# A change to a kernel

A Trainium2 kernel in raw Bass. Each change is traced through the code before it is run; then its result is given, and at the end why.

## The reference

~~~python
import numpy as np
import jax
import jax.numpy as jnp
def _softmax(x, axis=-1):
    return jax.nn.softmax(x, axis=axis)
def _gelu(x):
    return jax.nn.gelu(x, approximate=True)
def _silu(x):
    return jax.nn.silu(x)
def _sigmoid(x):
    return jax.nn.sigmoid(x)
def _layernorm(x, axis=-1, eps=1e-05):
    m = jnp.mean(x, axis=axis, keepdims=True)
    v = jnp.var(x, axis=axis, keepdims=True)
    return (x - m) / jnp.sqrt(v + eps)
def _scatter_add(tgt, idx, src, axis=0):
    return tgt.at[idx].add(src)
def _segment_sum(src, seg, n):
    return jax.ops.segment_sum(src, seg, n)
kernel_name = 'mk_adj_preln_d1_adj_r2_899471'
def setup_inputs(seed: int=0):
    np.random.seed(seed)
    _w = jnp.asarray
    def _rec_inputs():
        import jax
        import jax.numpy as jnp
        _gk = jax.random.key(seed)
        x = -0.0001071 + 1.001 * jax.random.normal(jax.random.fold_in(_gk, 1), (8, 1500, 64), jnp.float32)
        _a = jax.random.bernoulli(jax.random.fold_in(_gk, 2), 0.00266667, (8, 1500, 1500))
        _a = jnp.logical_or(_a, jnp.swapaxes(_a, -1, -2))
        _a = jnp.logical_or(_a, jnp.eye(1500, dtype=bool))
        _af = _a.astype(jnp.float32)
        adj = _af
        return (x, adj)
    x, adj = _rec_inputs()
    def _L0_gnn_setup():
        import jax, jax.numpy as jnp
        import numpy as np
        B, N, F = (2, 1500, 64)
        H, OUT, ATT = (4, 16, 16)
        DENSITY = 0.01
        key = jax.random.key(seed)
        ks = jax.random.split(key, 6)
        h = jax.random.normal(ks[0], (B, N, F), dtype=jnp.float32)
        a = (jax.random.uniform(ks[1], (B, N, N)) < DENSITY).astype(jnp.float32)
        glorot = lambda k, shape: jax.random.uniform(k, shape, jnp.float32, -1.0, 1.0) * jnp.sqrt(6.0 / (shape[-2] + shape[-1]))
        kernel = glorot(ks[2], (H, F, OUT))
        attention_kernel = glorot(ks[3], (H, F, ATT))
        attention_kernel_2 = glorot(ks[4], (H, F, ATT))
        bias = jax.random.normal(ks[5], (1, 1, H, OUT), dtype=jnp.float32) * 0.01
        return {'h': h, 'a': a, 'kernel': kernel, 'attention_kernel': attention_kernel, 'attention_kernel_2': attention_kernel_2, 'bias': bias}
    _L0_gnn_all = _L0_gnn_setup()
    _L0_gnn_in = {k: v for k, v in _L0_gnn_all.items() if k in ('kernel', 'attention_kernel', 'attention_kernel_2', 'bias')}
    del _L0_gnn_all
    return {'x': x, 'adj': adj, 'L0_gnn_kernel': _L0_gnn_in['kernel'], 'L0_gnn_attention_kernel': _L0_gnn_in['attention_kernel'], 'L0_gnn_attention_kernel_2': _L0_gnn_in['attention_kernel_2'], 'L0_gnn_bias': _L0_gnn_in['bias']}
def reference(x, adj, L0_gnn_kernel, L0_gnn_attention_kernel, L0_gnn_attention_kernel_2, L0_gnn_bias):
    import jax
    import jax.numpy as jnp
    def _L0_gnn_ref(h, a, kernel, attention_kernel, attention_kernel_2, bias):
        import jax, jax.numpy as jnp
        import numpy as np
        B, N, F = (2, 1500, 64)
        H, OUT, ATT = (4, 16, 16)
        DENSITY = 0.01
        feats = jnp.einsum('bnf,hfo->bhno', h, kernel)
        f_self = jnp.einsum('bnf,hfd->hbnd', h, attention_kernel)
        f_other = jnp.einsum('bnf,hfd->hbdn', h, attention_kernel_2)
        a_h = a[None]
        scores = jnp.einsum('hbnd,hbdm->hbnm', f_self, f_other)
        masked = a_h * scores
        masked = jnp.where(masked >= 0, masked, 0.2 * masked)
        masked = masked / jnp.sqrt(jnp.float32(ATT))
        masked = masked + jnp.where(a_h == 0, jnp.float32(-1000000000.0), jnp.float32(0.0))
        attn = jax.nn.softmax(masked, axis=-1)
        attn = attn * jnp.where(a_h == 0, jnp.float32(0.0), jnp.float32(1.0))
        attn = jnp.transpose(attn, (1, 0, 2, 3))
        node_features = jnp.einsum('bhnm,bhmo->bhno', attn, feats)
        node_features = node_features + jnp.transpose(bias, (0, 2, 1, 3))
        node_features = jax.nn.relu(node_features)
        node_features = jnp.transpose(node_features, (0, 2, 1, 3))
        return node_features.reshape(-1, N, H * OUT)
    h = jnp.maximum(_layernorm(x, axis=-1), 0.0)
    x = x + _L0_gnn_ref(h, adj, L0_gnn_kernel, L0_gnn_attention_kernel, L0_gnn_attention_kernel_2, L0_gnn_bias)
    return x
_drawn_inputs = setup_inputs
def setup_inputs(seed=0):
    import zlib
    import numpy as np
    out = dict(_drawn_inputs(seed))
    spreads = {}
    factors = {'L0_gnn_bias': 7.714}
    for name, (base, spread) in spreads.items():
        noise = np.random.default_rng([zlib.crc32(name.encode()), seed]).standard_normal(out[name].shape)
        drawn = base * np.exp(spread * noise) if base else spread * noise
        out[name] = jnp.asarray(drawn.astype(out[name].dtype))
    for name, factor in factors.items():
        out[name] = (out[name] * factor).astype(out[name].dtype)
    return out
~~~

## The kernel

This version passes the check below. Parts that the changes do not touch are left out, as marked.

~~~python
import numpy as np
B, N, F = 8, 1500, 64
H, D = 4, 16
P = 125
TILES = N // P
CHUNKS = 3
JT = TILES // CHUNKS
CN = JT * P
RING = 4
GROUPS = TILES // RING
UNITS = CHUNKS * TILES
PARTS = 6
KS = PARTS * D
SELF_PART = (0, 0, 0, 1, 1, 2)
OTHER_PART = (0, 1, 2, 0, 1, 0)
OC = D + 1
SLOPE = 0.2
EPS = 1e-5
BIG = float(2 ** 20)
TINY = 1e-30
SAFE = 192.0
BANK = 512
HEAD_STEPS = ("select", "adj", "leaky", "mask", "max", "negate", "keep", "recip", "scale")
TILE_STEPS = 1 + H * len(HEAD_STEPS) + 3
EARLY = 3
PLACED = 16 * 2 * PARTS
MASKED = 1e9
ACT_MASKS = (("steady", 0, 1), ("head", 0, 3), ("steady", 0, 3))
def gat_program(nc, x, adj, w_feat, w_self, w_other, bias, out):
    import concourse.bass as bass
    from concourse import mybir
    from contextlib import ExitStack
    f32, bf16, i32 = mybir.dt.float32, mybir.dt.bfloat16, mybir.dt.int32
    ALU, ACT, AX = mybir.AluOpType, mybir.ActivationFunctionType, mybir.AxisListType
    ds = bass.ds
    part_d = nc.dram_tensor("part_scratch", (2, H, D, 3, N), bf16, kind="Internal").ap()
# ... lines 37 to 40 left out
    with ctx:
        def sb(name, shape, dt):
            return ctx.enter_context(nc.sbuf_tensor(name, shape, dt))
        def pb(name, shape, dt):
            return ctx.enter_context(nc.psum_tensor(name, shape, dt))
        def sem(name):
            return ctx.enter_context(nc.semaphore(name))
        w_proj = sb("w_proj", [F, 2 * H * D], f32)
        w_f = sb("w_f", [F, H * D], f32)
        bias_bc = sb("bias_bc", [P, H * D], f32)
        ident_f = sb("ident_f", [128, 128], f32)
        ident_b = sb("ident_b", [128, 128], bf16)
        zeros = sb("zeros", [P, BANK], bf16)
        group_of = sb("group_of", [128, 32], bf16)
        half_neg = sb("half_neg", [P, TILES], f32)
# ... lines 56 to 67 left out
        part = sb("part", [128, 3, N], bf16)
        rest = sb("rest", [128, CN], f32)
        self_k = sb("self_k", [KS, 2, H, N], bf16)
        other_k = sb("other_k", [KS, 2, H, N], bf16)
        feats = sb("feats", [P, 2, TILES, H * OC], f32)
        norms = sb("norms", [96, B], f32)
        a_nat = sb("a_nat", [P, 2, JT, N], bf16)
        maskT = sb("maskT", [P, 2, TILES, CN], bf16)
        work = sb("work", [P, RING, H, CN], f32)
        ring_f = sb("ring_f", [P, RING, H, OC], f32)
        acc_sb = sb("acc_sb", [128, CN], f32)
        den = sb("den", [P, JT, H], f32)
        rec = sb("rec", [P, JT, H], f32)
        res = sb("res", [P, JT, H, D], f32)
        bank_a = pb("bank_a", [P, BANK], f32)
        banks_b = pb("banks_b", [P, H - 1, BANK], f32)
        tr_ps = pb("tr_ps", [P, JT, 256], bf16)
        acc_ps = pb("acc_ps", [128, BANK], f32)
        prep_ps = pb("prep_ps", [128, BANK], f32)
        o_ps = pb("o_ps", [P, JT, 128], f32)
# ... lines 88 to 100 left out
        g_other = self_k[0:F, :, :, :].rearrange("k s h n -> k (s h n)").bitcast(f32)[:, 0:N]
        g_head = self_k[0:F, :, :, :].rearrange("k s h n -> k (s h n)").bitcast(f32)[:, N:N + P]
        g_feats = feats[:, 0, :, :].rearrange("p m (h o) -> p m h o", h=H)
        g_banks = banks_b[:, :, 0:CN]
        self_f = self_k[:, :, :, :].rearrange("k s h n -> k (s h n)")
        other_f = other_k[:, :, :, :].rearrange("k s h n -> k (s h n)")
        a_nat_f = a_nat[:, :, :, :].rearrange("p s j n -> p (s j n)")
        maskT_f = maskT[:, :, :, :].rearrange("p s m n -> p (s m n)")
        feats_f = feats[:, :, :, :].rearrange("p s m c -> p (s m c)")
        const_loaded = sem("const_loaded")
        x_loaded = sem("x_loaded")
        const_made = sem("const_made")
        zero_made = sem("zero_made")
        adj_loaded = sem("adj_loaded")
# ... lines 115 to 119 left out
        split_g = sem("split_g")
        parts_out = sem("parts_out")
        parts_placed = sem("parts_placed")
        a_ready = sem("a_ready")
        b_ready = sem("b_ready")
        a_out = sem("a_out")
        b_out = sem("b_out")
        leaky = sem("leaky")
        probs = sem("probs")
        ring_ready = sem("ring_ready")
        unit_done = sem("unit_done")
        tr_made = sem("tr_made")
        tr_read = sem("tr_read")
        acc_read = sem("acc_read")
        o_made = sem("o_made")
        o_v = sem("o_v")
# ... lines 136 to 154 left out
        def U(b, c, m):
            return UNITS * b + TILES * c + m
        def K(b, c):
            return CHUNKS * b + c
        def HT(b, k):
            return 9 * b + 2 * k
        def PROJ(b, k):
            return 9 * b + 2 * k + 1
        def FEAT(b, k):
            return 9 * b + 6 + k
        def NORM(b):
            return 9 * b + 8
        def wait(eng, s, value):
            if isinstance(value, int) and value <= 0:
                return
            eng.wait_ge(s, value)
            if not isinstance(value, int) and (eng is nc.gpsimd or eng is nc.sync):
                eng.sem_inc(passed, 1)
        def read_mask(eng, t, k, m):
            to = maskT_f[:, ds((k % 2) * (TILES * CN) + CN * m, CN)].rearrange("p (j n) -> p j n", j=JT)
            wait(eng, tr_made, t + 1)
            if eng is nc.vector:
                ins = nc.vector.tensor_scalar(to, tr_ps[:, :, 0:P], -1.0, BIG, ALU.add, ALU.mult)
            else:
                ins = nc.scalar.activation(to, tr_ps[:, :, 0:P], ACT.Copy, bias=-BIG, scale=BIG)
            ins.then_inc(tr_read, 1)
        def by_flag(eng):
            eng.wait_ge(flag_made, 1)
            return eng.If(eng.value_load(flag[0:1, 0:1], min_val=0, max_val=1) == 1)
        def all_stored(eng):
            eng.wait_ge(stored, 16 * (B * CHUNKS + 1))
        def T(b, i):
            return TILES * b + i
        def VS(t, h, step):
            return TILE_STEPS * t + 1 + len(HEAD_STEPS) * h + HEAD_STEPS.index(step) + 1
        def norm_centre(eng, b):
            xb = x_sb[:, :, :, :].rearrange("p b i f -> p (b i f)")[:, ds(b * (TILES * F), TILES * F)]\
                .rearrange("p (i f) -> p i f", i=TILES)
            wait(eng, ln_v, 4 * b + 2)
            wait(eng, prep_made, HT(b - 1, 2) + 1)
            eng.tensor_tensor(centred[:, :, :], xb, mean[:, :].unsqueeze(2).to_broadcast([P, TILES, F]),
                              ALU.subtract).then_inc(ln_g, 1)
            wait(eng, ln_g, 4 * b + 1)
            eng.tensor_tensor(squared[:, :, :], centred[:, :, :], centred[:, :, :], ALU.mult).then_inc(ln_g, 1)
        def norm_rstd(b):
            wait(nc.gpsimd, ln_v, 4 * b + 4)
            nc.gpsimd.tensor_tensor(rstd[:, :], var_e[:, :], half_neg[:, :], ALU.pow).then_inc(ln_g, 1)
# ... lines 202 to 205 left out
        def split(eng, b, k):
            cols = slice(CN * k, CN * k + CN)
            if k == 0 and not isinstance(b, int):
                wait(eng, parts_out, 16 * (b - 1 + CHUNKS))
            wait(eng, prep_read, PROJ(b, k) + 1)
            n = 12 * b + 4 * k
            eng.tensor_copy(part[:, 0, cols], proj[:, cols]).then_inc(split_g, 1)
            wait(eng, split_g, n + 1)
            eng.tensor_tensor(rest[:, :], proj[:, cols], part[:, 0, cols], ALU.subtract).then_inc(split_g, 1)
            wait(eng, split_g, n + 2)
            eng.tensor_copy(part[:, 1, cols], rest[:, :]).then_inc(split_g, 1)
            wait(eng, split_g, n + 3)
            eng.tensor_tensor(part[:, 2, cols], rest[:, :], part[:, 1, cols], ALU.subtract).then_inc(split_g, 1)
            eng.tensor_tensor(proj_sq[:, cols], proj[:, cols], proj[:, cols], ALU.mult).then_inc(squared_g, 1)
        def finish(eng, b, c):
            n = 3 * K(b, c)
            xc = x_sb[:, :, :, :].rearrange("p b i f -> p (b i f)")[:, ds(K(b, c) * (JT * F), JT * F)]
            r = res[:, :, :, :].rearrange("p j h d -> p j (h d)")
            rf = res[:, :, :, :].rearrange("p j h d -> p (j h d)")
            wait(eng, o_v, n + 3)
            eng.tensor_tensor(r, r, bias_bc[:, :].unsqueeze(1).to_broadcast([P, JT, H * D]), ALU.add)\
              .then_inc(o_g, 1)
            wait(eng, o_g, n + 1)
            eng.tensor_scalar(rf, rf, 0.0, None, ALU.max).then_inc(o_g, 1)
            wait(eng, o_g, n + 2)
            eng.tensor_tensor(rf, rf, xc, ALU.add).then_inc(o_g, 1)
        @block.sync
        def _(sp):
            sp.dma_start(x_sb[:, 0, :, :], x_v[0]).then_inc(x_loaded, 16)
            sp.dma_start(w_proj[:, 0:H * D].rearrange("f (h d) -> f h d", h=H),
                         w_self.rearrange("h f d -> f h d")).then_inc(const_loaded, 16)
# ... lines 237 to 239 left out
                         w_feat.rearrange("h f d -> f h d")).then_inc(const_loaded, 16)
            sp.dma_start(bias_bc[:, :], bias.rearrange("a b h d -> (a b) (h d)").to_broadcast([P, H * D]))\
              .then_inc(const_loaded, 16)
            sp.wait_ge(x_loaded, 16)
            sp.dma_start(x_sb[:, 1, :, :], x_v[1]).then_inc(x_loaded, 16)
            def part_out(b, k=None):
                cols = slice(0, N) if k is None else slice(CN * k, CN * k + CN)
                wait(sp, split_g, 12 * (b + 1) if k is None else 4 * (k + 1))
                sp.dma_start(part_d.rearrange("s h d w n -> (s h d) w n")[:, :, cols], part[:, :, cols])\
                  .then_inc(parts_out, 16)
            def place(b, k=None):
                cols = slice(0, N) if k is None else slice(CN * k, CN * k + CN)
                wait(sp, parts_out, 16 * (b + CHUNKS if k is None else k + 1))
                if k is None:
                    wait(sp, b_ready, U(b - 1, 0, 0) + 1)
# ... lines 255 to 284 left out
            with by_flag(sp):
# ... lines 286 to 291 left out
                with sp.Fori(0, B * TILES - 1) as t:
# ... lines 293 to 296 left out
                    load(t + 1)
                sp.wait_ge(g_v, TILE_STEPS * B * TILES)
                sp.dma_start(outs[B * TILES - 1], res[:, 0, :, :].rearrange("p h d -> p (h d)")).then_inc(g_stored, 16)
                sp.wait_ge(g_stored, 16 * B * TILES)
        @block.gpsimd
        def _(pool):
            def load_adj(k):
                wait(pool, adj_loaded, 32 * k)
                wait(pool, tr_made, TILES * (k - 1))
                for rows in (slice(0, 112), slice(112, P)):
                    pool.dma_start(
                        a_nat_f[rows, ds((k % 2) * (JT * N), JT * N)].rearrange("p (o j n) -> p o j n", o=1, j=JT),
                        adj_v[ds(k, 1)].rearrange("o p j n -> p o j n")[rows]).then_inc(adj_loaded, 16)
            load_adj(0)
            nc.gpsimd.memset(ident_f[:, :], 0.0).then_inc(const_made, 1)
            nc.gpsimd.memset(ident_b[:, :], 0.0).then_inc(const_made, 1)
            nc.gpsimd.memset(group_of[:, 2 * H:], 0.0).then_inc(const_made, 1)
            nc.gpsimd.memset(group_of[:, 0:2 * H], 1.0).then_inc(const_made, 1)
            nc.gpsimd.memset(half_neg[:, :], -0.5).then_inc(const_made, 1)
            pool.wait_ge(const_made, 5)
            nc.gpsimd.affine_select(out=ident_f[:, :], in_=ident_f[:, :], compare_op=ALU.not_equal, fill=1.0,
                                    base=0, pattern=[[-1, 128]], channel_multiplier=1).then_inc(const_made, 1)
            nc.gpsimd.affine_select(out=ident_b[:, :], in_=ident_b[:, :], compare_op=ALU.not_equal, fill=1.0,
                                    base=0, pattern=[[-1, 128]], channel_multiplier=1).then_inc(const_made, 1)
            nc.gpsimd.affine_select(out=group_of[:, 0:2 * H], in_=group_of[:, 0:2 * H], compare_op=ALU.is_ge,
                                    fill=0.0, base=0, pattern=[[-D, 2 * H]], channel_multiplier=1)\
              .then_inc(const_made, 1)
            pool.wait_ge(const_made, 8)
            nc.gpsimd.affine_select(out=group_of[:, 0:2 * H], in_=group_of[:, 0:2 * H], compare_op=ALU.is_ge,
                                    fill=0.0, base=D - 1, pattern=[[D, 2 * H]], channel_multiplier=-1)\
              .then_inc(const_made, 1)
            def feed(b, c, m, s):
                u = U(b, c, m)
                wait(pool, unit_done, u - RING + 1)
                nc.gpsimd.tensor_copy(ring_f[:, s, :, :].rearrange("p h o -> p (h o)"),
                                      feats_f[:, ds((b % 2) * (TILES * H * OC) + (H * OC) * m, H * OC)])\
                  .then_inc(ring_ready, 1)
            def feeds(b, c, g, places=range(RING)):
                for s in places:
                    feed(b, c, g * RING + s, s)
            def head(b, c, first=False, last=False):
                if c == 0:
                    wait(pool, prep_read, FEAT(b, 1) + 1)
                feeds(b, c, 0, range(RING - 1))
                if c and not last:
                    split(pool, b + 1, 2 * (c - 1))
                feeds(b, c, 0, (RING - 1,))
                if not (last and c >= 1):
                    load_adj(K(b, c) + 2)
                if c == 0 and not first:
                    finish(pool, b - 1, CHUNKS - 1)
            def batch(b, last=False):
                if not last:
                    norm_centre(pool, b + 1)
                feeds(b, 0, 1)
                if not last:
                    norm_rstd(b + 1)
                    norm_scale(pool, b + 1)
                feeds(b, 0, 2)
                for c in range(1, CHUNKS):
                    head(b, c, last=last)
                    feeds(b, c, 1, range(2))
                    if c == 1 and not last:
                        split(pool, b + 1, 1)
                    feeds(b, c, 1, range(2, RING))
                    feeds(b, c, 2)
                    finish(pool, b, c - 1)
            pool.wait_ge(const_made, 9)
            pool.wait_ge(const_loaded, 64)
            pool.wait_ge(x_loaded, 16)
            norm_rstd(0)
            load_adj(1)
            head(0, 0, first=True)
            with pool.Fori(0, B - 1) as b:
                batch(b)
# ... lines 372 to 379 left out
        def _(act):
# ... lines 381 to 388 left out
            def read_feats(b, k, first=False):
                half = TILES // 2
                wait(act, prep_made, FEAT(b, k) + 1)
                if not first:
                    wait(act, ring_ready, U(b - 1, 0, 0) + 1)
                if first:
                    act.wait_ge(zero_made, 3)
                dst = feats_f[:, ds((b % 2) * (TILES * H * OC) + k * half * H * OC, half * H * OC)]\
                    .rearrange("p (t o) -> p t o", o=OC)[:, :, 0:D]
                nc.scalar.activation(dst, prep_ps[0:P, 0:half * F].rearrange("p (t o) -> p t o", o=D), ACT.Copy)\
                  .then_inc(prep_read, 1)
            def read_prep(b, step, first=False):
                if step < 6 and step % 2 == 0:
                    read_hT(b, step // 2)
                elif step < 6:
                    read_proj(b, step // 2)
                else:
                    read_feats(b, step - 6, first)
            def read_b(b, c, m, s):
                u = U(b, c, m)
                wait(act, b_ready, u + 1)
                wait(act, unit_done, u - RING + 1)
                nc.scalar.activation(work[:, s, 1:H, :], banks_b[:, :, 0:CN], ACT.Copy).then_inc(b_out, 1)
            def exps(u, s):
                wait(act, leaky, u + 1)
                nc.scalar.activation(work[:, s, :, :], work[:, s, :, :], ACT.Exp, scale=0.25).then_inc(probs, 1)
            def read_acc(k):
                wait(act, unit_done, TILES * (k + 1))
                nc.scalar.activation(acc_sb[:, :], acc_ps[:, 0:CN], ACT.Copy).then_inc(acc_read, 1)
            def head(b, c, first=False, last=False):
                for s in range(RING):
                    if s == RING - 1 and not first:
                        read_acc(K(b, c) - 1)
                    read_b(b, c, s, s)
                    if ("head", c, s) in ACT_MASKS and not (last and c == CHUNKS - 1):
                        read_mask(act, U(b, c, s) + TILES, K(b, c) + 1, s)
                    if c and not last:
                        read_prep(b + 1, RING * (c - 1) + s)
                    if not (first and s < 2):
                        exps(U(b, c, s) - 2, (s - 2) % RING)
            def steady(b, c, last_chunk=False):
                with act.Fori(1, GROUPS) as g:
                    for s in range(RING):
                        m = g * RING + s
                        read_b(b, c, m, s)
                        if ("steady", c, s) in ACT_MASKS and not last_chunk:
                            read_mask(act, U(b, c, m) + TILES, K(b, c) + 1, m)
                        exps(U(b, c, m) - 2, (s - 2) % RING)
            def batch(b, last=False):
                steady(b, 0)
                for c in range(1, CHUNKS):
                    head(b, c, last=last)
                    steady(b, c, last_chunk=last and c == CHUNKS - 1)
            for m in range(EARLY):
                read_mask(act, m, 0, m)
            for step in range(8):
                read_prep(0, step, first=True)
                read_mask(act, EARLY + step, 0, EARLY + step)
            for m in range(EARLY + 8, TILES):
                read_mask(act, m, 0, m)
            head(0, 0, first=True)
            with act.Fori(0, B - 1) as b:
                batch(b)
# ... lines 452 to 484 left out
        def _(dve):
# ... lines 486 to 488 left out
            def norm_sum(b):
                wait(dve, x_loaded, 16 * (b + 1))
                wait(dve, ln_g, 4 * b)
                xb = x_sb[:, :, :, :].rearrange("p b i f -> p (b i f)")[:, ds(b * (TILES * F), TILES * F)]\
                    .rearrange("p (i f) -> p i f", i=TILES)
                nc.vector.tensor_reduce(sums[:, :], xb, AX.X, ALU.add).then_inc(ln_v, 1)
                wait(dve, ln_v, 4 * b + 1)
                nc.vector.tensor_scalar(mean[:, :], sums[:, :], 1.0 / F, None, ALU.mult).then_inc(ln_v, 1)
            def norm_var(b):
                wait(dve, ln_g, 4 * b + 2)
                nc.vector.tensor_reduce(var_s[:, :], squared[:, :, :], AX.X, ALU.add).then_inc(ln_v, 1)
                wait(dve, ln_v, 4 * b + 3)
                nc.vector.tensor_scalar(var_e[:, :], var_s[:, :], 1.0 / F, EPS, ALU.mult, ALU.add).then_inc(ln_v, 1)
            def unit(b, c, m, s, part, last_chunk=False):
                u, k = U(b, c, m), K(b, c)
                wait(dve, a_ready, u + 1)
                wait(dve, unit_done, u - RING + 1)
                wait(dve, tr_read, u + 1)
                mask = maskT_f[:, ds((k % 2) * (TILES * CN) + CN * m, CN)]
                nc.vector.tensor_tensor(work[:, s, 0, :], bank_a[:, 0:CN], mask, ALU.add).then_inc(a_out, 1)
                if (part, c, s) not in ACT_MASKS and not last_chunk:
                    read_mask(dve, u + TILES, k + 1, m)
            def leak(u, s):
                wait(dve, a_out, u + 1)
                wait(dve, b_out, u + 1)
                w = work[:, s, :, :].rearrange("p h n -> p (h n)")
                nc.vector.scalar_tensor_tensor(w, w, SLOPE, w, ALU.mult, ALU.max).then_inc(leaky, 1)
            def chunk_end(b, c):
                n = 3 * K(b, c)
                o = o_ps[:, :, :].rearrange("p j (h r) -> p j h r", h=H)
                wait(dve, o_made, K(b, c) + 1)
                wait(dve, stored, 16 * (K(b, c) + 1))
                nc.vector.tensor_scalar(den[:, :, :], o[:, :, :, D], TINY, None, ALU.max).then_inc(o_v, 1)
                wait(dve, o_v, n + 1)
                nc.vector.reciprocal(rec[:, :, :], den[:, :, :]).then_inc(o_v, 1)
                wait(dve, o_v, n + 2)
                nc.vector.tensor_tensor(res[:, :, :, :], o[:, :, :, 0:D],
                                        rec[:, :, :].unsqueeze(3).to_broadcast([P, JT, H, D]), ALU.mult)\
                  .then_inc(o_v, 1)
            def read_norm(b):
                wait(dve, prep_made, NORM(b) + 1)
                nc.vector.tensor_reduce(norms[:, ds(b, 1)], prep_ps[0:96, 0:CN], AX.X, ALU.max).then_inc(prep_read, 1)
            def head(b, c, first=False, last=False):
                for s in range(RING):
                    unit(b, c, s, s, "head", last_chunk=last and c == CHUNKS - 1)
                    if not (first and s == 0):
                        leak(U(b, c, s) - 1, (s - 1) % RING)
                    if c == 0 and s == 0:
                        read_norm(b)
                if not first:
                    chunk_end(*((b - 1, CHUNKS - 1) if c == 0 else (b, c - 1)))
            def group(b, c, g, last_chunk=False):
                for s in range(RING):
                    unit(b, c, g * RING + s, s, "steady", last_chunk)
                    leak(U(b, c, g * RING + s) - 1, (s - 1) % RING)
            def steady(b, c, last_chunk=False):
                with dve.Fori(1, GROUPS) as g:
                    group(b, c, g, last_chunk)
            def batch(b, last=False):
                if not last:
                    norm_sum(b + 1)
                group(b, 0, 1)
                if not last:
                    norm_var(b + 1)
                group(b, 0, 2)
                for c in range(1, CHUNKS):
                    head(b, c, last=last)
                    steady(b, c, last_chunk=last and c == CHUNKS - 1)
            norm_sum(0)
            norm_centre(dve, 0)
            norm_var(0)
# ... lines 560 to 643 left out
        def _(pe):
# ... lines 645 to 653 left out
            def make_proj(b, k):
                wait(pe, prep_read, PROJ(b, k))
                mm(prep_ps[:, 0:CN], w_proj[:, :], hT[:, CN * k:CN * k + CN], start=True, stop=True)\
                    .then_inc(prep_made, 1)
            def make_feats(b, k):
                wait(pe, prep_read, FEAT(b, k))
                half = TILES // 2
                for t in range(half):
                    i = half * k + t
                    ins = mm(prep_ps[0:P, F * t:F * t + F], hT[:, P * i:P * i + P], w_f[:, :], start=True, stop=True)
                ins.then_inc(prep_made, 1)
            def make_norm(b):
                wait(pe, squared_g, CHUNKS * (b + 1))
                wait(pe, prep_read, NORM(b))
                for k in range(3):
                    ins = mm(prep_ps[32 * k:32 * k + 32, 0:CN], group_of[:, :], proj_sq[:, CN * k:CN * k + CN],
                             start=True, stop=True)
                ins.then_inc(prep_made, 1)
            def prep(b, step):
                if step < 6 and step % 2 == 0:
                    make_hT(b, step // 2)
                elif step < 6:
                    make_proj(b, step // 2)
                else:
                    make_feats(b, step - 6)
            def transpose_mask(t, k, m):
                wait(pe, tr_read, t)
                for j in range(JT):
                    ins = nc.tensor.transpose(tr_ps[:, j, 0:P],
                                              a_nat_f[:, ds((k % 2) * (JT * N) + j * N + P * m, P)],
                                              ident_b[0:P, 0:P])
                ins.then_inc(tr_made, 1)
            def scores(b, c, m):
                u, k = U(b, c, m), K(b, c)
                slot = (b % 2) * (H * N)
                mask = maskT_f[:, ds((k % 2) * (TILES * CN) + CN * m, CN)]
                def head_scores(h, to, stop):
                    return mm(to, other_f[:, ds(slot + h * N + P * m, P)], self_f[:, ds(slot + h * N + CN * c, CN)],
                              start=True, stop=stop)
                wait(pe, b_out, u)
                for h in range(1, H):
                    head_scores(h, banks_b[:, h - 1, 0:CN], False)
                wait(pe, tr_read, u + 1)
                for h in range(1, H):
                    ins = mm(banks_b[:, h - 1, 0:CN], ident_b[0:P, 0:P], mask, start=False, stop=True)
                ins.then_inc(b_ready, 1)
                wait(pe, a_out, u)
                head_scores(0, bank_a[:, 0:CN], True).then_inc(a_ready, 1)
            def multiply(u, s, start=False):
                wait(pe, ring_ready, u + 1)
                wait(pe, probs, u + 1)
                if start:
                    mm(acc_ps[:, 0:CN], zeros[:, 0:128], zeros[:, 0:CN], start=True, stop=True)
                for h in range(H):
                    ins = mm(acc_ps[32 * h:32 * h + OC, 0:CN], ring_f[:, s, h, :], work[:, s, h, :],
                             start=False, stop=True, skip_group_check=True)
                ins.then_inc(unit_done, 1)
            def turn_acc(k):
                wait(pe, acc_read, k + 1)
                for j in range(JT):
                    ins = nc.tensor.transpose(o_ps[:, j, :], acc_sb[:, P * j:P * j + P], ident_f[:, :])
                ins.then_inc(o_made, 1)
            def head(b, c, first=False, last=False):
                k = K(b, c)
                if c == 0:
                    wait(pe, parts_placed, PLACED if first else PLACED * (b + CHUNKS))
                for s in range(RING):
                    u = U(b, c, s)
                    if c == 1 and not last:
                        if s == 0:
                            wait(pe, ln_g, 4 * (b + 1) + 4)
                            pe.sem_inc(passed, 1)
                    scores(b, c, s)
                    if not (last and c == CHUNKS - 1):
                        if s == 0:
                            wait(pe, adj_loaded, 32 * (k + 2))
                        transpose_mask(u + TILES, k + 1, s)
                    if c == 0 and s == 0:
                        make_norm(b)
                    if c and not last:
                        prep(b + 1, RING * (c - 1) + s)
                    if s < 3:
                        if not first:
                            multiply(u - 3, (s - 3) % RING)
                    else:
                        if not first:
                            turn_acc(k - 1)
                        multiply(u - 3, 0, start=True)
            def steady(b, c, last_chunk=False):
                with pe.Fori(1, GROUPS) as g:
                    if c == 0:
                        wait(pe, parts_placed, PLACED * (b + g + 1))
                    for s in range(RING):
                        m = g * RING + s
                        u = U(b, c, m)
                        scores(b, c, m)
                        if not last_chunk:
                            transpose_mask(u + TILES, K(b, c) + 1, m)
                        multiply(u - 3, (s - 3) % RING)
            def batch(b, last=False):
                steady(b, 0)
                for c in range(1, CHUNKS):
                    head(b, c, last=last)
                    steady(b, c, last_chunk=last and c == CHUNKS - 1)
            pe.wait_ge(const_made, 9)
            pe.wait_ge(adj_loaded, 32)
            for m in range(EARLY):
                transpose_mask(m, 0, m)
            pe.wait_ge(const_loaded, 64)
            pe.wait_ge(zero_made, 3)
            pe.wait_ge(ln_g, 4)
            for step in range(8):
                prep(0, step)
                transpose_mask(EARLY + step, 0, EARLY + step)
            for m in range(EARLY + 8, TILES):
                transpose_mask(m, 0, m)
            head(0, 0, first=True)
            with pe.Fori(0, B - 1) as b:
                batch(b)
                head(b + 1, 0)
            batch(B - 1, last=True)
            pe.wait_ge(top_v, 1)
            mm(prep_ps[0:1, 0:96], top[:, :], ident_f[0:96, 0:96], start=True, stop=True).then_inc(top_turned, 1)
            for s in range(1, RING):
                multiply(U(B, 0, 0) - RING + s, s)
# ... lines 779 to 825 left out
_INS = ["x", "adj", "L0_gnn_kernel", "L0_gnn_attention_kernel", "L0_gnn_attention_kernel_2", "L0_gnn_bias"]
def kernel(**inputs):
# ... lines 828 to 832 left out
    for name in _INS:
        a = np.ascontiguousarray(inputs[name])
        arrays[name] = a
        args.append(nc.dram_tensor(name, a.shape, mybir.dt.from_np(a.dtype), kind="ExternalInput").ap())
    args.append(nc.dram_tensor("out", (B, N, H * D), mybir.dt.float32, kind="ExternalOutput").ap())
# ... lines 838 to 841 left out
~~~

## The check

Each version is built for the chip and then run in the instruction-level simulator with its race detector on. The run must end, and the outputs must be finite and agree with the reference within bounds. A version can fail by a data race, a semaphore race, a deadlock, NaN or inf, wrong values, a read of memory that it has not written, or a refusal by the build. The simulator fills memory that was never written with NaN and refuses most reads of bytes that still belong to an earlier tile. The race detector takes semaphore waits and drains, with what follows from them, as order. Queue order serves between TensorE's matmuls and transposes, except in the row-tile case below; on another engine it does not order a compute instruction's write after an earlier compute instruction's read, whatever the distance. It also counts as data races, when nothing orders them, two engines on one PSUM bank and 32-partition quadrant, reads included; two matmuls from different row tiles of one tiling mode into one bank and quadrant; and two Pool instructions in which different Q7 cores both read or both write the same 16 partitions, the cores being counted from each operand's start partition. A wait on an engine's compute instruction covers its earlier compute instructions. Most reads of SBUF or PSUM bytes last written under another tensor's name are refused, padding included.

## Change 1, to the kernel above

~~~diff
--- before.py
+++ after.py
@@ -22,10 +22,9 @@
 BANK = 512
 HEAD_STEPS = ("select", "adj", "leaky", "mask", "max", "negate", "keep", "recip", "scale")
 TILE_STEPS = 1 + H * len(HEAD_STEPS) + 3
-EARLY = 3
 PLACED = 16 * 2 * PARTS
 MASKED = 1e9
-ACT_MASKS = (("steady", 0, 1), ("head", 0, 3), ("steady", 0, 3))
+TWO_HEADS = ((0, 1), (1, 1), (2, 1))
 def gat_program(nc, x, adj, w_feat, w_self, w_other, bias, out):
     import concourse.bass as bass
     from concourse import mybir
@@ -49,7 +48,8 @@
         w_f = sb("w_f", [F, H * D], f32)
         bias_bc = sb("bias_bc", [P, H * D], f32)
         ident_f = sb("ident_f", [128, 128], f32)
-        ident_b = sb("ident_b", [128, 128], bf16)
+        edge_or_big = sb("edge_or_big", [P + 1, P], bf16)
+        ones = sb("ones", [1, CN], bf16)
         zeros = sb("zeros", [P, BANK], bf16)
         group_of = sb("group_of", [128, 32], bf16)
         half_neg = sb("half_neg", [P, TILES], f32)
@@ -71,17 +71,14 @@
         other_k = sb("other_k", [KS, 2, H, N], bf16)
         feats = sb("feats", [P, 2, TILES, H * OC], f32)
         norms = sb("norms", [96, B], f32)
-        a_nat = sb("a_nat", [P, 2, JT, N], bf16)
-        maskT = sb("maskT", [P, 2, TILES, CN], bf16)
+        a_nat = sb("a_nat", [P + 1, 2, JT, N], bf16)
         work = sb("work", [P, RING, H, CN], f32)
         ring_f = sb("ring_f", [P, RING, H, OC], f32)
         acc_sb = sb("acc_sb", [128, CN], f32)
         den = sb("den", [P, JT, H], f32)
         rec = sb("rec", [P, JT, H], f32)
         res = sb("res", [P, JT, H, D], f32)
-        bank_a = pb("bank_a", [P, BANK], f32)
-        banks_b = pb("banks_b", [P, H - 1, BANK], f32)
-        tr_ps = pb("tr_ps", [P, JT, 256], bf16)
+        score_ps = pb("score_ps", [P, 1 + H, BANK], f32)
         acc_ps = pb("acc_ps", [128, BANK], f32)
         prep_ps = pb("prep_ps", [128, BANK], f32)
         o_ps = pb("o_ps", [P, JT, 128], f32)
@@ -101,11 +98,10 @@
         g_other = self_k[0:F, :, :, :].rearrange("k s h n -> k (s h n)").bitcast(f32)[:, 0:N]
         g_head = self_k[0:F, :, :, :].rearrange("k s h n -> k (s h n)").bitcast(f32)[:, N:N + P]
         g_feats = feats[:, 0, :, :].rearrange("p m (h o) -> p m h o", h=H)
-        g_banks = banks_b[:, :, 0:CN]
+        g_banks = score_ps[:, 2:5, 0:CN]
         self_f = self_k[:, :, :, :].rearrange("k s h n -> k (s h n)")
         other_f = other_k[:, :, :, :].rearrange("k s h n -> k (s h n)")
         a_nat_f = a_nat[:, :, :, :].rearrange("p s j n -> p (s j n)")
-        maskT_f = maskT[:, :, :, :].rearrange("p s m n -> p (s m n)")
         feats_f = feats[:, :, :, :].rearrange("p s m c -> p (s m c)")
         const_loaded = sem("const_loaded")
         x_loaded = sem("x_loaded")
@@ -120,6 +116,8 @@
         split_g = sem("split_g")
         parts_out = sem("parts_out")
         parts_placed = sem("parts_placed")
+        ones_made = sem("ones_made")
+        ones_placed = sem("ones_placed")
         a_ready = sem("a_ready")
         b_ready = sem("b_ready")
         a_out = sem("a_out")
@@ -128,8 +126,6 @@
         probs = sem("probs")
         ring_ready = sem("ring_ready")
         unit_done = sem("unit_done")
-        tr_made = sem("tr_made")
-        tr_read = sem("tr_read")
         acc_read = sem("acc_read")
         o_made = sem("o_made")
         o_v = sem("o_v")
@@ -170,14 +166,8 @@
             eng.wait_ge(s, value)
             if not isinstance(value, int) and (eng is nc.gpsimd or eng is nc.sync):
                 eng.sem_inc(passed, 1)
-        def read_mask(eng, t, k, m):
-            to = maskT_f[:, ds((k % 2) * (TILES * CN) + CN * m, CN)].rearrange("p (j n) -> p j n", j=JT)
-            wait(eng, tr_made, t + 1)
-            if eng is nc.vector:
-                ins = nc.vector.tensor_scalar(to, tr_ps[:, :, 0:P], -1.0, BIG, ALU.add, ALU.mult)
-            else:
-                ins = nc.scalar.activation(to, tr_ps[:, :, 0:P], ACT.Copy, bias=-BIG, scale=BIG)
-            ins.then_inc(tr_read, 1)
+        def heads_of_dve(c, s):
+            return 2 if (c, s) in TWO_HEADS else 1
         def by_flag(eng):
             eng.wait_ge(flag_made, 1)
             return eng.If(eng.value_load(flag[0:1, 0:1], min_val=0, max_val=1) == 1)
@@ -240,6 +230,9 @@
                          w_feat.rearrange("h f d -> f h d")).then_inc(const_loaded, 16)
             sp.dma_start(bias_bc[:, :], bias.rearrange("a b h d -> (a b) (h d)").to_broadcast([P, H * D]))\
               .then_inc(const_loaded, 16)
+            sp.wait_ge(ones_made, 1)
+            sp.dma_start(a_nat_f[P:P + 1, :].rearrange("p (r n) -> p r n", n=CN),
+                         ones[:, :].unsqueeze(1).to_broadcast([1, 2 * JT * N // CN, CN])).then_inc(ones_placed, 16)
             sp.wait_ge(x_loaded, 16)
             sp.dma_start(x_sb[:, 1, :, :], x_v[1]).then_inc(x_loaded, 16)
             def part_out(b, k=None):
@@ -302,22 +295,23 @@
         def _(pool):
             def load_adj(k):
                 wait(pool, adj_loaded, 32 * k)
-                wait(pool, tr_made, TILES * (k - 1))
+                wait(pool, b_ready, TILES * (k - 1))
                 for rows in (slice(0, 112), slice(112, P)):
                     pool.dma_start(
                         a_nat_f[rows, ds((k % 2) * (JT * N), JT * N)].rearrange("p (o j n) -> p o j n", o=1, j=JT),
                         adj_v[ds(k, 1)].rearrange("o p j n -> p o j n")[rows]).then_inc(adj_loaded, 16)
             load_adj(0)
+            nc.gpsimd.memset(ones[:, :], 1.0).then_inc(ones_made, 1)
             nc.gpsimd.memset(ident_f[:, :], 0.0).then_inc(const_made, 1)
-            nc.gpsimd.memset(ident_b[:, :], 0.0).then_inc(const_made, 1)
+            nc.gpsimd.memset(edge_or_big[:, :], 0.0).then_inc(const_made, 1)
             nc.gpsimd.memset(group_of[:, 2 * H:], 0.0).then_inc(const_made, 1)
             nc.gpsimd.memset(group_of[:, 0:2 * H], 1.0).then_inc(const_made, 1)
             nc.gpsimd.memset(half_neg[:, :], -0.5).then_inc(const_made, 1)
             pool.wait_ge(const_made, 5)
             nc.gpsimd.affine_select(out=ident_f[:, :], in_=ident_f[:, :], compare_op=ALU.not_equal, fill=1.0,
                                     base=0, pattern=[[-1, 128]], channel_multiplier=1).then_inc(const_made, 1)
-            nc.gpsimd.affine_select(out=ident_b[:, :], in_=ident_b[:, :], compare_op=ALU.not_equal, fill=1.0,
-                                    base=0, pattern=[[-1, 128]], channel_multiplier=1).then_inc(const_made, 1)
+            nc.gpsimd.affine_select(out=edge_or_big[:, :], in_=edge_or_big[:, :], compare_op=ALU.not_equal, fill=BIG,
+                                    base=0, pattern=[[-1, P]], channel_multiplier=1).then_inc(const_made, 1)
             nc.gpsimd.affine_select(out=group_of[:, 0:2 * H], in_=group_of[:, 0:2 * H], compare_op=ALU.is_ge,
                                     fill=0.0, base=0, pattern=[[-D, 2 * H]], channel_multiplier=1)\
               .then_inc(const_made, 1)
@@ -325,6 +319,8 @@
             nc.gpsimd.affine_select(out=group_of[:, 0:2 * H], in_=group_of[:, 0:2 * H], compare_op=ALU.is_ge,
                                     fill=0.0, base=D - 1, pattern=[[D, 2 * H]], channel_multiplier=-1)\
               .then_inc(const_made, 1)
+            nc.gpsimd.affine_select(out=edge_or_big[:, :], in_=edge_or_big[:, :], compare_op=ALU.is_ge, fill=-BIG,
+                                    base=P - 1, pattern=[[0, P]], channel_multiplier=-1).then_inc(const_made, 1)
             def feed(b, c, m, s):
                 u = U(b, c, m)
                 wait(pool, unit_done, u - RING + 1)
@@ -341,8 +337,8 @@
                 if c and not last:
                     split(pool, b + 1, 2 * (c - 1))
                 feeds(b, c, 0, (RING - 1,))
-                if not (last and c >= 1):
-                    load_adj(K(b, c) + 2)
+                if not (last and c == CHUNKS - 1):
+                    load_adj(K(b, c) + 1)
                 if c == 0 and not first:
                     finish(pool, b - 1, CHUNKS - 1)
             def batch(b, last=False):
@@ -361,11 +357,10 @@
                     feeds(b, c, 1, range(2, RING))
                     feeds(b, c, 2)
                     finish(pool, b, c - 1)
-            pool.wait_ge(const_made, 9)
+            pool.wait_ge(const_made, 10)
             pool.wait_ge(const_loaded, 64)
             pool.wait_ge(x_loaded, 16)
             norm_rstd(0)
-            load_adj(1)
             head(0, 0, first=True)
             with pool.Fori(0, B - 1) as b:
                 batch(b)
@@ -406,9 +401,10 @@
                     read_feats(b, step - 6, first)
             def read_b(b, c, m, s):
                 u = U(b, c, m)
+                n = heads_of_dve(c, s)
                 wait(act, b_ready, u + 1)
                 wait(act, unit_done, u - RING + 1)
-                nc.scalar.activation(work[:, s, 1:H, :], banks_b[:, :, 0:CN], ACT.Copy).then_inc(b_out, 1)
+                nc.scalar.activation(work[:, s, n:H, :], score_ps[:, 1 + n:, 0:CN], ACT.Copy).then_inc(b_out, 1)
             def exps(u, s):
                 wait(act, leaky, u + 1)
                 nc.scalar.activation(work[:, s, :, :], work[:, s, :, :], ACT.Exp, scale=0.25).then_inc(probs, 1)
@@ -420,32 +416,23 @@
                     if s == RING - 1 and not first:
                         read_acc(K(b, c) - 1)
                     read_b(b, c, s, s)
-                    if ("head", c, s) in ACT_MASKS and not (last and c == CHUNKS - 1):
-                        read_mask(act, U(b, c, s) + TILES, K(b, c) + 1, s)
                     if c and not last:
                         read_prep(b + 1, RING * (c - 1) + s)
                     if not (first and s < 2):
                         exps(U(b, c, s) - 2, (s - 2) % RING)
-            def steady(b, c, last_chunk=False):
+            def steady(b, c):
                 with act.Fori(1, GROUPS) as g:
                     for s in range(RING):
                         m = g * RING + s
                         read_b(b, c, m, s)
-                        if ("steady", c, s) in ACT_MASKS and not last_chunk:
-                            read_mask(act, U(b, c, m) + TILES, K(b, c) + 1, m)
                         exps(U(b, c, m) - 2, (s - 2) % RING)
             def batch(b, last=False):
                 steady(b, 0)
                 for c in range(1, CHUNKS):
                     head(b, c, last=last)
-                    steady(b, c, last_chunk=last and c == CHUNKS - 1)
-            for m in range(EARLY):
-                read_mask(act, m, 0, m)
+                    steady(b, c)
             for step in range(8):
                 read_prep(0, step, first=True)
-                read_mask(act, EARLY + step, 0, EARLY + step)
-            for m in range(EARLY + 8, TILES):
-                read_mask(act, m, 0, m)
             head(0, 0, first=True)
             with act.Fori(0, B - 1) as b:
                 batch(b)
@@ -499,15 +486,11 @@
                 nc.vector.tensor_reduce(var_s[:, :], squared[:, :, :], AX.X, ALU.add).then_inc(ln_v, 1)
                 wait(dve, ln_v, 4 * b + 3)
                 nc.vector.tensor_scalar(var_e[:, :], var_s[:, :], 1.0 / F, EPS, ALU.mult, ALU.add).then_inc(ln_v, 1)
-            def unit(b, c, m, s, part, last_chunk=False):
-                u, k = U(b, c, m), K(b, c)
+            def unit(b, c, m, s):
+                u, n = U(b, c, m), heads_of_dve(c, s)
                 wait(dve, a_ready, u + 1)
                 wait(dve, unit_done, u - RING + 1)
-                wait(dve, tr_read, u + 1)
-                mask = maskT_f[:, ds((k % 2) * (TILES * CN) + CN * m, CN)]
-                nc.vector.tensor_tensor(work[:, s, 0, :], bank_a[:, 0:CN], mask, ALU.add).then_inc(a_out, 1)
-                if (part, c, s) not in ACT_MASKS and not last_chunk:
-                    read_mask(dve, u + TILES, k + 1, m)
+                nc.vector.tensor_copy(work[:, s, 0:n, :], score_ps[:, s % 2:s % 2 + n, 0:CN]).then_inc(a_out, 1)
             def leak(u, s):
                 wait(dve, a_out, u + 1)
                 wait(dve, b_out, u + 1)
@@ -530,20 +513,20 @@
                 nc.vector.tensor_reduce(norms[:, ds(b, 1)], prep_ps[0:96, 0:CN], AX.X, ALU.max).then_inc(prep_read, 1)
             def head(b, c, first=False, last=False):
                 for s in range(RING):
-                    unit(b, c, s, s, "head", last_chunk=last and c == CHUNKS - 1)
+                    unit(b, c, s, s)
                     if not (first and s == 0):
                         leak(U(b, c, s) - 1, (s - 1) % RING)
                     if c == 0 and s == 0:
                         read_norm(b)
                 if not first:
                     chunk_end(*((b - 1, CHUNKS - 1) if c == 0 else (b, c - 1)))
-            def group(b, c, g, last_chunk=False):
+            def group(b, c, g):
                 for s in range(RING):
-                    unit(b, c, g * RING + s, s, "steady", last_chunk)
+                    unit(b, c, g * RING + s, s)
                     leak(U(b, c, g * RING + s) - 1, (s - 1) % RING)
-            def steady(b, c, last_chunk=False):
+            def steady(b, c):
                 with dve.Fori(1, GROUPS) as g:
-                    group(b, c, g, last_chunk)
+                    group(b, c, g)
             def batch(b, last=False):
                 if not last:
                     norm_sum(b + 1)
@@ -553,7 +536,7 @@
                 group(b, 0, 2)
                 for c in range(1, CHUNKS):
                     head(b, c, last=last)
-                    steady(b, c, last_chunk=last and c == CHUNKS - 1)
+                    steady(b, c)
             norm_sum(0)
             norm_centre(dve, 0)
             norm_var(0)
@@ -676,29 +659,27 @@
                     make_proj(b, step // 2)
                 else:
                     make_feats(b, step - 6)
-            def transpose_mask(t, k, m):
-                wait(pe, tr_read, t)
-                for j in range(JT):
-                    ins = nc.tensor.transpose(tr_ps[:, j, 0:P],
-                                              a_nat_f[:, ds((k % 2) * (JT * N) + j * N + P * m, P)],
-                                              ident_b[0:P, 0:P])
-                ins.then_inc(tr_made, 1)
-            def scores(b, c, m):
-                u, k = U(b, c, m), K(b, c)
+            def scores(b, c, m, s):
+                u, k, n = U(b, c, m), K(b, c), heads_of_dve(c, s)
                 slot = (b % 2) * (H * N)
-                mask = maskT_f[:, ds((k % 2) * (TILES * CN) + CN * m, CN)]
-                def head_scores(h, to, stop):
-                    return mm(to, other_f[:, ds(slot + h * N + P * m, P)], self_f[:, ds(slot + h * N + CN * c, CN)],
-                              start=True, stop=stop)
+                before_two = heads_of_dve(c, s - 1) == 2 if s else any((x, RING - 1) in TWO_HEADS for x in range(CHUNKS))
+                def masked_scores(h):
+                    bank = s % 2 if h == 0 else 1 + h
+                    for j in range(JT):
+                        mm(score_ps[:, bank, P * j:P * j + P], a_nat_f[:, ds((k % 2) * (JT * N) + j * N + P * m, P)],
+                           edge_or_big[:, :], start=True, stop=True)
+                    return mm(score_ps[:, bank, 0:CN], other_f[:, ds(slot + h * N + P * m, P)],
+                              self_f[:, ds(slot + h * N + CN * c, CN)], start=False, stop=True, skip_group_check=True)
                 wait(pe, b_out, u)
-                for h in range(1, H):
-                    head_scores(h, banks_b[:, h - 1, 0:CN], False)
-                wait(pe, tr_read, u + 1)
-                for h in range(1, H):
-                    ins = mm(banks_b[:, h - 1, 0:CN], ident_b[0:P, 0:P], mask, start=False, stop=True)
+                for h in range(H - 1, n - 1, -1):
+                    if h == 1 and before_two:
+                        wait(pe, a_out, u)
+                    ins = masked_scores(h)
                 ins.then_inc(b_ready, 1)
-                wait(pe, a_out, u)
-                head_scores(0, bank_a[:, 0:CN], True).then_inc(a_ready, 1)
+                wait(pe, a_out, u - 1)
+                for h in range(n):
+                    ins = masked_scores(h)
+                ins.then_inc(a_ready, 1)
             def multiply(u, s, start=False):
                 wait(pe, ring_ready, u + 1)
                 wait(pe, probs, u + 1)
@@ -715,6 +696,7 @@
                 ins.then_inc(o_made, 1)
             def head(b, c, first=False, last=False):
                 k = K(b, c)
+                wait(pe, adj_loaded, 32 * (k + 1))
                 if c == 0:
                     wait(pe, parts_placed, PLACED if first else PLACED * (b + CHUNKS))
                 for s in range(RING):
@@ -723,11 +705,7 @@
                         if s == 0:
                             wait(pe, ln_g, 4 * (b + 1) + 4)
                             pe.sem_inc(passed, 1)
-                    scores(b, c, s)
-                    if not (last and c == CHUNKS - 1):
-                        if s == 0:
-                            wait(pe, adj_loaded, 32 * (k + 2))
-                        transpose_mask(u + TILES, k + 1, s)
+                    scores(b, c, s, s)
                     if c == 0 and s == 0:
                         make_norm(b)
                     if c and not last:
@@ -739,34 +717,27 @@
                         if not first:
                             turn_acc(k - 1)
                         multiply(u - 3, 0, start=True)
-            def steady(b, c, last_chunk=False):
+            def steady(b, c):
                 with pe.Fori(1, GROUPS) as g:
                     if c == 0:
                         wait(pe, parts_placed, PLACED * (b + g + 1))
                     for s in range(RING):
                         m = g * RING + s
                         u = U(b, c, m)
-                        scores(b, c, m)
-                        if not last_chunk:
-                            transpose_mask(u + TILES, K(b, c) + 1, m)
+                        scores(b, c, m, s)
                         multiply(u - 3, (s - 3) % RING)
             def batch(b, last=False):
                 steady(b, 0)
                 for c in range(1, CHUNKS):
                     head(b, c, last=last)
-                    steady(b, c, last_chunk=last and c == CHUNKS - 1)
-            pe.wait_ge(const_made, 9)
-            pe.wait_ge(adj_loaded, 32)
-            for m in range(EARLY):
-                transpose_mask(m, 0, m)
+                    steady(b, c)
+            pe.wait_ge(const_made, 10)
             pe.wait_ge(const_loaded, 64)
             pe.wait_ge(zero_made, 3)
             pe.wait_ge(ln_g, 4)
             for step in range(8):
                 prep(0, step)
-                transpose_mask(EARLY + step, 0, EARLY + step)
-            for m in range(EARLY + 8, TILES):
-                transpose_mask(m, 0, m)
+            pe.wait_ge(ones_placed, 16)
             head(0, 0, first=True)
             with pe.Fori(0, B - 1) as b:
                 batch(b)
~~~

### Trace

1. The hunks, in order.
   - Constants: `EARLY` and `ACT_MASKS` go; `TWO_HEADS` = (c, 1) for each c.
   - SBUF: `ident_b` becomes `edge_or_big` [126, 125] bf16; `ones` [1, 500] is new; `a_nat` grows to 126 partitions; `maskT` goes.
   - PSUM: `bank_a`, `banks_b` and `tr_ps` become `score_ps` [125, 5, 512] f32; `g_banks` becomes `score_ps[:, 2:5]`.
   - Semaphores: `ones_made` and `ones_placed` come; `tr_made` and `tr_read` go.
   - `read_mask` goes; `heads_of_dve` comes.
   - SP: a DMA of ones into partition 125 of `a_nat`.
   - Pool: `load_adj` waits on `b_ready`; memsets and selects build `edge_or_big`; `const_made` ends at 10; `load_adj(K + 1)` is issued from each head.
   - ACT: `read_b` copies heads n..3 from banks 1+n..4; mask reads go.
   - DVE: `unit` becomes a copy from banks s%2..s%2+n-1.
   - PE: transposes go; `masked_scores` builds mask plus score in one bank; `head` waits on `adj_loaded`.

2. PSUM space. `score_ps` takes 5 banks, and `acc_ps`, `prep_ps` and `o_ps` (4 x 128 x 4 = 2048 bytes) one each, so 8 banks. SBUF shrinks by `maskT` (2 x 12 x 500 x 2 = 24000 bytes per partition), far more than `ones` adds. Space closes.

3. Contents of `edge_or_big`. The memset covers 126 rows. The first select keeps values where p - n is not 0, so the diagonal becomes BIG; row 125 gives 125 - n >= 1 and stays 0. The second select tests 124 - p >= 0, false only at p = 125, so that row becomes -BIG. `pool.wait_ge(const_made, 5)` precedes the first select, and `wait_ge(const_made, 8)` the second. The count is 5 + 3 + 1 + 1 = 10, and Pool and PE wait for 10. 2^20 is exact in bf16.

4. Partition 125 of `a_nat`. The view `a_nat_f[P:P + 1, :]` has 12000 elements, 24 runs of 500, and the source broadcasts `ones` 2*4*1500/500 = 24 times. SP waits on `ones_made`, and PE runs `pe.wait_ge(ones_placed, 16)` before `head(0, 0)`. `load_adj` writes rows 0..124 only. Every byte of the 126-row operand is written before it is read.

5. Does `load_adj` overwrite a slot still in use? `wait(pool, b_ready, TILES * (k - 1))` covers only the ACT-side heads of the last unit, while head 0 of that unit reads `a_nat` after the `b_ready` increment. For k = 2, issued from `head(0, 1)` (K = 1): units 0..11 used slot 0, and `b_ready >= 12` leaves unit 11's head 0 open. Before the call, however, `feeds(b, c, 0, (RING - 1,))` waits `unit_done >= 15 - 4 + 1 = 12`, and the multiply of unit 11 follows its scores on PE. A wait on it covers the earlier matmuls. The slot is free. In the last batch, `head(7, 1)` loads chunk 23 and `head(7, 2)` loads nothing, so 24 chunks in all.

6. The PE wait on adjacency. `wait(pe, adj_loaded, 32 * (k + 1))` sits in each head. Load k + 1 starts only after `adj_loaded >= 32 * (k + 1)`, so increments of different loads do not mix. `load_adj(K)` is issued in head K - 1 and needs `unit_done >= 12(K - 1)`, which PE reaches without chunk K. No cycle.

7. Banks between PE, ACT and DVE. Head 0 uses bank s % 2, head h uses bank 1 + h.
   - Unit 0 (n = 1): PE writes banks 4, 3, 2, then 0. ACT reads 2..4, DVE reads 0.
   - Unit 1 (n = 2): `wait(pe, b_out, 1)`, banks 4 and 3, `b_ready`; then `wait(pe, a_out, 0)` and banks 1 and 2. Bank 2 was last read by ACT in unit 0, covered by `b_out >= 1`. DVE copies banks 1:3, ACT banks 3:5.
   - Unit 2: `before_two` holds, so bank 2 is preceded by `wait(pe, a_out, 2)`, covering DVE's unit 1. Bank 0 waits `a_out >= 1`, covering unit 0.
   - Unit 3: `heads_of_dve(c, 2)` is 1, so no extra wait; bank 2 was read by ACT, covered by `b_out >= 3`; bank 1 waits `a_out >= 2`, covering unit 1.
   - Unit 143, the last of batch 3 (s = 3), repeats unit 3. At s = 0, `any((x, 3) ...)` is false, and unit u - 1 had n = 1.
   No two engines meet in one bank. The writes to `work` split at n on both sides, and `leak` waits for both.

8. What does `masked_scores` put in a bank? The product is the sum over p of a[j*125 + p, m'] * BIG * (p = n) minus BIG, which is BIG * (a - 1), the mask with self nodes in the free dimension. The orientation matches the score matmul [other node, self node]. Operands are 126 x 125 bf16 from partition 0, legal.

9. The accumulate flags there. The lines are
   `for j in range(JT): mm(score_ps[:, bank, P * j:P * j + P], ..., start=True, stop=True)`
   and then `mm(score_ps[:, bank, 0:CN], ..., start=False, stop=True, skip_group_check=True)`.
   Does the last matmul add to all 500 columns? The Trainium skill's PSUM page states that a first-in-group matmul clears the written bits of the whole 2 KiB bank in the quadrants it writes, not just of its own columns, and leaves the data; a later matmul without the flag adds where the bit is set and overwrites where it is clear.
   - j = 0: all bits cleared, columns 0..124 set.
   - j = 1: all bits cleared again, columns 125..249 set; 0..124 now clear.
   - j = 2: only 250..374 set.
   - j = 3: only 375..499 set.
   - Scores over 0..499: columns 375..499 add to the mask, columns 0..374 are overwritten by the bare score.
   All four pieces touch the same four quadrants (125 partitions), so nothing keeps the earlier bits. `skip_group_check=True` leaves no stated reason to refuse.

10. Does the older code depend on the same reading? `multiply` issues one start over 128 columns x CN and then adds in four quadrants; the old `head_scores` used one start over CN. Each has a single start per bank before the adds. `make_feats` issues 6 starts in one bank but adds nothing. The new lines are the only place where later starts clear bits that an add then needs.

11. Consequence. In each chunk, three quarters of the self nodes lose the mask: the score is copied to `work`, made leaky, and exponentiated with scale 0.25. Non-edges get exp of an ordinary score rather than exp of about -52429 = 0. The denominator sums some 1500 terms instead of about 9, and the features are averaged over all nodes. Scores are dot products of 16 values of ordinary size, so the exponentials stay finite. Rows 0..374 of every 500 deviate by order one.

12. The general path behind the flag, and `make_hT` and other left-out parts, cannot be checked for use of removed names. ACT, DVE and PE lose their `tr_made`/`tr_read` waits, but those guarded only removed buffers.

13. Ranking. No race, cycle or unwritten read appears in the printed lines. The repeated `start=True` in one bank is certain on every schedule, raises no error, and shows only in the comparison. The forecast is wrong values, finite, in most output rows.

Verdict before the run: it gives wrong values (chance of passing: 6 in 100).

### Result

The version gave wrong values.

~~~text
output 0 (8, 1500, 64): relative error 1.588e-01 (under 2e-2 is asked for); farthest at (2, 698, 49): 0.8852781057357788 for 2.752135992050171
~~~

## Trying a fix

Step 9 found it. The error of 1.588e-01 fits scores that lost their mask: node 698 of batch 2 is column 198 of chunk 1, below 375, where `start=True` at j = 2 and 3 cleared the bits. Only j = 0 may start.

~~~diff
--- before.py
+++ after.py
@@ -668,5 +668,5 @@
                     for j in range(JT):
                         mm(score_ps[:, bank, P * j:P * j + P], a_nat_f[:, ds((k % 2) * (JT * N) + j * N + P * m, P)],
-                           edge_or_big[:, :], start=True, stop=True)
+                           edge_or_big[:, :], start=j == 0, stop=True, skip_group_check=True)
                     return mm(score_ps[:, bank, 0:CN], other_f[:, ds(slot + h * N + P * m, P)],
                               self_f[:, ds(slot + h * N + CN * c, CN)], start=False, stop=True, skip_group_check=True)
~~~

With one start per bank, j = 0 clears all four quadrants; j = 1, 2 and 3 find their columns clear and overwrite them; the score then adds to all 500 columns. Edges get BIG - BIG = 0 exactly, so scores survive. `multiply` already passes the same group flags. No count or bank changes. The remaining risk is a second fault hidden by the wrong values, or a refusal of the unstarted pieces; both look small. Chance of passing: 92 in 100.

The patched version passed the check.

The pass bears out the cause: with one start per bank the mask reaches all 500 columns; the patched version was not run on a chip. The patch cures the fault and gives up nothing of the change, and no other printed place adds across repeated starts. `start=j == 0` and `skip_group_check=True` were run together, so whether the second is needed on these pieces is not proven.

## Why change 1 failed

The rule that decides is the one step 9 takes from the Trainium skill's page "PSUM — Partial Sum Buffer": a flagged matmul clears the written bits of its whole bank in the quadrants it writes. Before the change, `head_scores` opened each bank with one start over all `CN` columns, and the transposed pieces lay in `tr_ps`, where nothing was added.

A chip would be harmed: the page reports the clearing as measured on trn2, with no error raised. This kernel itself was not run on a chip.

The trace in hindsight. The forecast was right. Step 9 decided it, by following the written bits through j = 0 to j = 3 and then the score matmul. The "by order one" of step 11 is loose: the farthest value is off by 1.867, while the relative error is 0.159. Recounted: the per-chunk loss is 375 of 500 columns; the free-slot count in step 5 is 15 - 4 + 1 = 12; the last load is K(7, 1) + 1 = 23; the masked exponent in step 11 is -1048576 x 0.2 x 0.25, about -52429. Step 8's row index rests on `adj_v`, whose definition is not printed, and step 12 left the unprinted code open. The patched version differs from the failing one only in the start and group-check arguments, so its pass settles those doubts for what the check runs, together with the bank handover of step 7 and the slot reuse of step 5, as far as the simulator goes.

To carry over. When a change fills one PSUM bank piecewise and then accumulates across the pieces, trace the written bits of the whole bank after each `start=True`: on trn2, within one such fill, only the first matmul into that bank and those quadrants may carry it. The next fill may start again once the earlier sums are complete and read.
